# A change to a kernel

A Trainium2 kernel in raw Bass. Each change is traced through the code before it is run; then its result is given, and at the end why.

## The inputs

From the reference program:

~~~python
kernel_name = 'mk_metaformer_d2_conv_nhwc768_r4_4c4161'
~~~

The reference program's inputs, by name, type and shape:

~~~text
x: float32 [8, 16, 16, 192]
L0_conv_qkv_w: float32 [576, 192]
L0_conv_qkv_b: float32 [576]
L0_conv_proj_w: float32 [192, 192]
L0_conv_proj_b: float32 [192]
L0_conv_rel_pos_h: float32 [27, 16]
L0_conv_rel_pos_w: float32 [27, 16]
L0_ffn_in_weight: float32 [768, 192]
L0_ffn_in_bias: float32 [768]
L0_ffn_out_weight: float32 [768, 192]
L1_conv_w1: complex64 [4, 48, 48]
L1_conv_b1: complex64 [4, 48]
L1_conv_w2: complex64 [4, 48, 48]
L1_conv_b2: complex64 [4, 48]
L1_conv_Wb: float32 [192, 192]
L1_conv_bb: float32 [192]
L1_ffn_gate_w: float32 [8, 192]
L1_ffn_w1: float32 [8, 192, 768]
L1_ffn_b1: float32 [8, 768]
L1_ffn_w2: float32 [8, 768, 192]
L1_ffn_b2: float32 [8, 192]
~~~

## The kernel

This version passes the check below. Parts that the changes do not touch are left out, as marked.

~~~python
from contextlib import ExitStack
import concourse.bass as bass
from concourse import mybir
F32 = mybir.dt.float32
BF16 = mybir.dt.bfloat16
I32 = mybir.dt.int32
ALU = mybir.AluOpType
ACT = mybir.ActivationFunctionType
X = mybir.AxisListType.X
ds = bass.ds
P = 128
NIMG = 8
SIDE = 16
TOK = SIDE * SIDE
NTOK = NIMG * TOK
NT = NTOK // P
D = 192
C = 96
WS = 14
WIN = WS * WS
NH = 12
HD = 16
NPAIR = NH // 2
# ... lines 24 to 32 left out
HID = 768
HT = HID // P
FREQ = SIDE * (SIDE // 2 + 1)
FT = FREQ // 2
# ... lines 37 to 42 stand in the diff
MAX_AT = [range(3 * j, min(3 * j + 3, 20)) for j in range(7)] + [range(0)] * 3
def metaformer(nc, a, out):
    with ExitStack() as ctx:
        def sb(name, shape, dt=F32, stack=ctx):
            return stack.enter_context(nc.sbuf_tensor(name, shape, dt))
        def sem(name):
            return ctx.enter_context(nc.semaphore(name))
        def dram(name, shape, dt=F32):
            return nc.dram_tensor(name, shape, dt, kind="Internal").ap()
        ps = ctx.enter_context(nc.psum_tensor("ps", [P, 8, 512], F32))
        q_d = [dram(f"q_d{k}", (D, NTOK), dt) for k, dt in enumerate((F32, BF16))]
# ... lines 54 to 60 stand in the diff
        stat = sb("stat", [P, NT, 6])
        mv = sb("mv", [P, NT, 2])
        rstd = sb("rstd", [P, NT])
        att = ExitStack()
        v_all = sb("v_all", [P, 2 * NIMG + NIMG + 1, D], stack=att)
# ... lines 66 to 88 left out
        proj.close()
        rels = sb("rels", [84, 2, NTOK], stack=pre)
        lowr = sb("lowr", [84, 2, NTOK], BF16, stack=pre)
        pre.close()
# ... lines 93 to 155 stand in the diff
        s = {n: sem(n) for n in names.split()}
        from_one = ("xt1_ok q1_ok k1_ok k1_low v1_ok t1 k1_out0 k1_out1 o_ok t_exp pv o_out res t4 f_ps "
                    "a_x a_y2 a_out e_ys").split()
# ... lines 159 to 165 left out
        def rel_copies(eng, copy, r):
            kind = r % 2
            out_ = rels[:, kind, :].rearrange("p (b t) -> p b t", b=NIMG)
            for j in range(4):
                eng.wait_ge(s["rel_ps"], 4 * r + j + 1)
                bank = ps[0:84, 4 * kind + j, :]
                if kind == 0:
                    rows = bank.rearrange("p (r x) -> p r x", r=4)
# ... lines 174 to 189 left out
        def _(sp):
# ... lines 191 to 240 left out
            def max_rows(p, n):
                sp.wait_ge(s["m_row_ok"], 2 * p + 2)
                for e in range(2):
                    r = e * HALF + AUG - 1
                    row = qa[r:r + 1, n, :].rearrange("o (b t) -> o b t", b=NIMG)
                    for q in range(2):
                        sp.dma_start(row[:, :, 98 * q:98 * q + 98],
                                     mrow[16 * e + 8 * q:16 * e + 8 * q + 8, n, :]).then_inc(s["m_in"], 16)
                    row = qa[r:r + 1, n, :].rearrange("o (bp t) -> o bp t", bp=NIMG // 2)
                    for par in range(2):
                        sp.dma_start(row[:, :, TOK * par + WIN:TOK * par + TOK],
                                     erow[4 * e:4 * e + 4, n, HALF * par + 4:HALF * par + 64]).then_inc(s["m_in"], 16)
            keys_stored(sp)
            sp.wait_ge(s["q1_out"], 64)
            for k in range(2):
                sp.wait_ge(s[f"rel_out{k}"], 64)
            sp.wait_ge(s["c_low"], 6)
            load_pair(0, 0, 1)
# ... lines 259 to 264 stand in the diff
                    sp.wait_ge(s["m_ps"], 20 * p + 20)
                    load_pair(p + 2, n, 1)
                if rows:
                    max_rows(p + 1, 1 - n)
                sp.wait_ge(s["o_ok"], 1 + 2 * p + 2)
# ... lines 270 to 316 stand in the diff
                sp.wait_ge(s[f"sc{k}"], 16 * (NT // 2, NT // 2, NT)[k])
            for j in range(XB):
                sp.dma_start(xs[:, j, :], xs_d[j * P:(j + 1) * P, :]).then_inc(s[f"xs_in{j}"], 16)
            rounds = NTILE // XB - 1
            with sp.Fori(0, rounds) as it:
                for u in range(XB):
                    sp.wait_ge(s["e_ys"], 1 + XB * it + u + 1)
                    sp.dma_start(xs[:, u, :], xs_d[ds((XB + u) * P + it * (XB * P), P), :]
                                 ).then_inc(s[f"xs_in{u}"], 16)
            for j in range(XB * (rounds + 1), NTILE):
                sp.wait_ge(s["e_ys"], 1 + j - XB + 1)
                sp.dma_start(xs[:, j % XB, :], xs_d[j * P:(j + 1) * P, :]).then_inc(s[f"xs_in{j % XB}"], 16)
        @block.gpsimd
        def _(pool):
            done = [0]
# ... lines 332 to 342 left out
            def values(p, nbuf):
                for lo, hi, rows in ((0, 2 * NIMG, 98), (2 * NIMG, 3 * NIMG + 1, P)):
                    nc.gpsimd.tensor_copy(
                        vp[0:rows, nbuf, lo:hi, :, 0:HD],
                        v_all[0:rows, lo:hi, ds(p * 32, 32)].rearrange("p k (e d) -> p k e d", e=2)
                    ).then_inc(s["v_pair"], 1)
                    pool.wait_ge(s["v_pair"], p * 2 + (1 if lo == 0 else 2))
# ... lines 350 to 372 stand in the diff
            pool.wait_ge(s["g_slot"], 2)
            pool.wait_ge(s["g_n"], NT + 2)
            pool.wait_ge(s["slots_in"], 16)
            for k in range(2):
                for t in range(NT):
                    if k == 1 and t % (NT // 2) == 0:
                        pool.wait_ge(s["g_w2"], 2 * t // NT + 1)
                    nc.gpsimd.indirect_dma_start(
                        xs_d[:, :], bass.IndirectOffsetOnAxis(ap=slot_i[:, k, t:t + 1], axis=0),
                        xnm[:, t, :], None).then_inc(s["sc2" if k else f"sc{2 * t // NT}"], 16)
            pool.wait_ge(s["res_out"], 32)
            acc = out.rearrange("t p d -> (t p) d")
            for j in range(NTILE):
# ... lines 386 to 388 left out
                nc.gpsimd.indirect_dma_start(
                    acc, bass.IndirectOffsetOnAxis(ap=place_i[:, j % 2:j % 2 + 1], axis=0), ys[:, j % 2, :], None,
                    compute_op=ALU.add).then_inc(s["added"], 16)
            pool.wait_ge(s["added"], 16 * NTILE)
        @block.scalar
# ... lines 394 to 404 stand in the diff
                    copy(xt1[0:C, u, :, 0:TOK], ps[0:C, u, :].rearrange("p (c t) -> p c t", c=2), "xt1_ok")
                for u in range(2):
                    act.wait_ge(s["q1_ps"], 2 * it + u + 1)
                    copy(qt[:, :, ds(u * TOK + it * (2 * TOK), TOK)],
# ... lines 409 to 422 left out
            def exps(p, n, more):
                for tu in range(20):
# ... lines 425 to 428 left out
                    if tu < 4:
                        e, k = tu // 2, tu % 2
                        nc.scalar.activation(pte[:, e, k, :], ps[:, 2 + tu % 2, 0:NIMG * EDGE], ACT.Exp
                                             ).then_inc(s["t_exp"], 1)
                    else:
                        if tu % 2 == 0:
                            act.wait_ge(s["pv"], 1 + 10 * p + (j - 1 if j >= 4 else 0))
                        nc.scalar.activation(pt[:, (tu - 4) % 4, :], ps[0:98, 2 + tu % 2, 0:2 * WIN], ACT.Exp
                                             ).then_inc(s["t_exp"], 1)
            def turn_max(p, n):
                act.wait_ge(s["m_turned"], p + 1)
                nc.scalar.activation(mrow[:, n, :], ps[0:32, 4, 0:98], ACT.Copy).then_inc(s["m_row_ok"], 1)
                nc.scalar.activation(erow[:, n, :], ps[0:8, 4, P:2 * P], ACT.Copy).then_inc(s["m_row_ok"], 1)
            turn_max(0, 0)
            with act.Fori(0, NPAIR // 2 - 1) as it:
                for n in range(2):
# ... lines 445 to 479 stand in the diff
                for h in range(2):
                    act.wait_ge(s["e_h"], 2 * j + h + 1)
                    nc.scalar.activation(hs[:, 384 * h:384 * h + 384], ps[:, 1 + h, 0:384], ACT.Gelu
# ... lines 483 to 490 left out
            with act.Fori(0, (NTILE - 3) // XB) as it:
                for u in range(XB):
                    gelu(XB * it + u + 1)
                    turned(XB * it + u + 2)
            gelu(NTILE - 2)
            turned(NTILE - 1)
            gelu(NTILE - 1)
# ... lines 498 to 522 stand in the diff
                    normal(xn1[:, k // 2, k % 2:k % 2 + 1, :], it * 4 + k).then_inc(s["n1"], 1)
                for u in range(2):
                    dve.wait_ge(s["k1_ps"], 2 * it + u + 1)
                    dve.wait_ge(s[f"k1_out{u}"], 1 + it * 64)
                    nc.vector.tensor_scalar(kst[:, u, :, :], ps[0:C, 3:5, 0:KBLK], HD ** -0.5, None, ALU.mult
# ... lines 528 to 542 left out
            def copy(dst, src, done):
                nc.vector.tensor_copy(dst, src).then_inc(s[done], 1)
            for r in range(4):
# ... lines 546 to 551 left out
                if r >= 2:
                    dve.wait_ge(s[f"rel_out{r % 2}"], 32)
                copy(lowr[:, r % 2, :], rels[:, r % 2, :], "low_ok")
            def maxima(p, n, mu):
                dve.wait_ge(s["m_ps"], 20 * p + mu + 1)
                if mu < 16:
                    e, b = mu % 2, mu // 2
                    dst = negm[0:98, n, 16 * e + b:16 * e + b + 9:8]
                    src = ps[0:98, mu % 2, 0:2 * WIN].rearrange("p (q k) -> p q k", q=2)
                else:
                    e, hb = (mu - 16) // 2, mu % 2
                    dst = nege[:, n, 4 * e + 2 * hb:4 * e + 2 * hb + 2]
                    src = ps[:, mu % 2, :].rearrange("p (q k) -> p q k", q=2)
# ... lines 565 to 573 stand in the diff
                        for mu in MAX_AT[j]:
                            maxima(p + 1, 1 - n, mu)
# ... lines 576 to 580 left out
            with dve.Fori(0, NPAIR // 2 - 1) as it:
                for n in range(2):
# ... lines 583 to 632 stand in the diff
                ins.then_inc(s["gchain"], 1)
                if wait:
                    dve.wait_ge(s["gchain"], chain[0])
            def per8(v):
                return v.unsqueeze(2).broadcast_to([P, NT, NE])
            tt, red = nc.vector.tensor_tensor, nc.vector.tensor_reduce
            dve.wait_ge(s["moe_in"], 16 * 7)
            nc.vector.tensor_copy(xnm[:, :, D + 1], places[:]).then_inc(s["g_n"], 1)
# ... lines 641 to 660 left out
            link(nc.vector.tensor_scalar(v16["den"][:], v16["den"][:], 1e-9, None, ALU.add))
# ... lines 662 to 664 left out
            nc.vector.tensor_copy(xnm[:, :, D], v16["w1"][:]).then_inc(s["g_n"], 1)
# ... lines 666 to 672 left out
            link(nc.vector.tensor_copy(v8["cnt"][:], cum_et[:, :, NT - 1]))
            link(tt(cmp40[:], v8["cnt"][:].unsqueeze(2).broadcast_to([P, NE, 40]), step128[:], ALU.is_gt))
            link(red(v8["padded"][:], cmp40[:], X, ALU.add))
            link(nc.vector.tensor_scalar(v8["padded"][:], v8["padded"][:], float(P), None, ALU.mult))
            link(nc.vector.tensor_tensor_scan(v8["end"][:], ones[:, 0:NE], v8["padded"][:], 0.0, ALU.mult, ALU.add))
# ... lines 678 to 691 left out
            for k in range(2):
                half = slice(k * NT // 2, (k + 1) * NT // 2)
                dve.wait_ge(s[f"sc{k}"], 16 * NT // 2)
                nc.vector.tensor_copy(xnm[:, half, D], v16["w2"][:, half]).then_inc(s["g_w2"], 1)
# ... lines 696 to 724 left out
        def _(pe):
            mm = nc.tensor.matmul
            def two(dst, lhs, rhs):
                mm(dst, lhs(0)[0:C], rhs(0)[0:C], start=True, stop=False)
                return mm(dst, lhs(1), rhs(1), start=False, stop=True)
# ... lines 730 to 769 left out
            for r in range(4):
                gq, kind = r // 2, r % 2
                qi = qt[:, gq, :].rearrange("p (b t) -> p b t", b=NIMG)
                for j in range(4):
                    bank = 4 * kind + j
                    if r >= 2:
                        rel_done(pe, r - 2)
                    for q in range(4):
                        i = 4 * j + q
                        table = (relw if kind else relh)[:, i % WS, :]
                        dst = ps[0:84, bank, q * P:(q + 1) * P]
# ... lines 781 to 789 left out
            def max_unit(p, n, mu):
# ... lines 791 to 800 left out
                else:
                    e, hb = (mu - 16) // 2, mu % 2
                    for k in range(4):
                        b = 4 * hb + k
                        par, q = b % 2, k // 2
# ... lines 806 to 815 left out
                nc.tensor.transpose(ps[0:8, 4, P:2 * P], nege[:, n, :], ident[:]).then_inc(s["m_turned"], 1)
            def score_unit(p, n, tu):
# ... lines 818 to 821 left out
                bank = 2 + tu % 2
# ... lines 823 to 839 left out
            def product(p, n, w):
                pe.wait_ge(s["t_exp"], 1 + 20 * p + 2 * w + 2)
                if w < 2:
                    e = w
                    for k in range(2):
                        for par in range(2):
                            r = HALF * par + 32 * e
                            dst = ps[r:r + 32, 5 + k, :].rearrange("p (q t) -> p q t", q=2)[:, :, WIN:]
# ... lines 848 to 854 left out
                else:
                    b = w - 2
                    k, q, par = b // 4, (b // 2) % 2, b % 2
# ... lines 858 to 889 left out
            with pe.Fori(0, NPAIR // 2 - 1) as it:
                for n in range(2):
# ... lines 892 to 917 stand in the diff
                        pe.wait_ge(s["h_ok"], it * HT + m - 2)
                    two(ps[:, 2 + m % 3, :], lambda c: win[:, c, m * P:(m + 1) * P], lambda c: xt[:, c, :]
# ... lines 920 to 947 stand in the diff
                    for c in range(2):
                        for r in range(2):
# ... lines 950 to 986 stand in the diff
            both = g["both"][:].rearrange("p t e -> p (t e)")
            mm(ps[:, 3, 0:NT * NE], tri[:], both, start=True, stop=True).then_inc(s["g_rank"], 1)
            mm(ps[:, 4, 0:NT * NE], ones[:], both, start=True, stop=True).then_inc(s["g_rank"], 1)
# ... lines 990 to 997 left out
            def first(j):
# ... lines 999 to 1037 left out
def constants():
# ... lines 1039 to 1041 left out
    win = (w >= WS) * 1 + (h >= WS) * 2
# ... lines 1043 to 1067 left out
    dft = np.concatenate([spec.real, spec.imag], 1)[order].astype(np.float32)
# ... lines 1069 to 1071 left out
    idft = np.stack(inv, 1).astype(np.float32)
    j = np.arange(40, dtype=np.float32)
    scan0 = np.ones((P, NE, NT), np.float32)
# ... lines 1075 to 1109 left out
def layout(v):
# ... lines 1111 to 1122 left out
    def parts(z):
        return z.view(np.float32).reshape(z.shape + (2,))
    w1, w2 = parts(np.ascontiguousarray(v["L1_conv_w1"])), parts(np.ascontiguousarray(v["L1_conv_w2"]))
# ... lines 1126 to 1150 left out
~~~

## The check

Each version is built for the chip and then run in the instruction-level simulator with its race detector on. The run must end, and the outputs must be finite and agree with the reference within bounds. A version can fail by a data race, a semaphore race, a deadlock, NaN or inf, wrong values, a read of memory that it has not written, or a refusal by the build. The simulator fills memory that was never written with NaN and refuses most reads of bytes that still belong to an earlier tile.

## Change 1, to the kernel above

~~~diff
--- before.py
+++ after.py
@@ -37,6 +37,7 @@
 NE = 8
 NTILE = 39
 NSLOT = NTILE * P
+GROUPS = NT // 4
 DX = D + 2
 XB = 4
 BIG = -1.0e30
@@ -54,7 +55,6 @@
         k_d = [dram(f"k_d{k}", (D, KCOLS), dt) for k, dt in enumerate((F32, BF16))]
         rel_d = [[dram(f"rel{r}_d{k}", (NH * WS, NTOK), dt) for r in "hw"] for k, dt in enumerate((F32, BF16))]
         o_d = dram("o_d", (D, NTOK))
-        sum_d = dram("sum_d", (D, NTOK))
         xs_d = dram("xs_d", (NSLOT, DX))
         x = sb("x", [P, NT, D])
         ident = sb("ident", [P, P])
@@ -93,63 +93,74 @@
         pt = sb("pt", [98, 4, 2 * WIN], stack=att)
         pte = sb("pte", [P, 2, 2, NIMG * EDGE], stack=att)
         ot = sb("ot", [P, 2, 512], stack=att)
+        rsum = sb("rsum", [P, 2, 512], stack=att)
         att.close()
+        def memory(offset, end):
+            pos = [offset]
+            def place(name, shape, dt=F32):
+                t = nc.alloc_sbuf_tensor_at(name, shape, dt, offset=pos[0])
+                size = 4
+                for n in shape[1:]:
+                    size *= n
+                pos[0] += -(-size // 32) * 32
+                assert pos[0] <= end
+                return t
+            return place
         w1e = sb("w1e", [C + 1, NE, 2, HID])
         w2e = sb("w2e", [P, NE, HT, D])
         b2e = sb("b2e", [P, NE, D])
-        late = ExitStack()
-        ao = sb("ao", [C + 1, 2, 2, TOK], stack=late)
-        osum = sb("osum", [C, 2, 2, TOK], stack=late)
-        wproj = sb("wproj", [C + 1, 2, D], stack=late)
-        win = sb("win", [C + 1, 2, HID], stack=late)
-        wout = sb("wout", [P, HT, D], stack=late)
-        xn = sb("xn", [P, 4, D], stack=late)
-        xt = sb("xt", [C + 1, 2, 512], stack=late)
-        ht = sb("ht", [P, HT, 512], stack=late)
-        wb = sb("wb", [C + 1, 2, D], stack=late)
-        dft = sb("dft", [P, 2, 2 * FREQ], stack=late)
-        idft = sb("idft", [FT, 2, 2, TOK], stack=late)
-        aw1 = sb("aw1", [C, 2, 3, C], stack=late)
-        aw2 = sb("aw2", [C, 2, 2, 2, C], stack=late)
-        ab1 = sb("ab1", [C, 2, 2], stack=late)
-        ab2 = sb("ab2", [FT, 4 * C], stack=late)
-        xf = sb("xf", [C, 2, 2, 2, FREQ], stack=late)
-        y1 = sb("y1", [C, 2, 2, 2, FREQ], stack=late)
-        y2 = sb("y2", [FT, 2, 2, 4 * C], stack=late)
-        late.close()
-        xnm = sb("xnm", [P, NT, DX])
-        places = sb("places", [P, NT])
-        xtm = sb("xtm", [C, 2, 512])
-        gate = sb("gate", [C, 2, NE])
-        tri = sb("tri", [P, P])
-        ones = sb("ones", [P, P])
-        rev = sb("rev", [P, NT, NE])
-        step128 = sb("step128", [P, NE, 40])
-        g = {n: sb("g_" + n, [P, NT, NE]) for n in
+        up = memory(177152, 229376)
+        ao = up("ao", [C + 1, 2, NTOK])
+        wproj = up("wproj", [C + 1, 2, D])
+        win = up("win", [C + 1, 2, HID])
+        wout = up("wout", [P, HT, D])
+        xt = up("xt", [C + 1, 2, 512])
+        wb = up("wb", [C + 1, 2, D])
+        dft = up("dft", [P, 2, 2 * FREQ])
+        idft = up("idft", [FT, 2, 2, TOK])
+        aw1 = up("aw1", [C, 2, 3, C])
+        aw2 = up("aw2", [C, 2, 2, 2, C])
+        ab1 = up("ab1", [C, 2, 2])
+        ab2 = up("ab2", [FT, 4 * C])
+        down = memory(122048, 177152)
+        xn = down("xn", [P, 4, D])
+        xf = down("xf", [C, 2, 2, 2, FREQ])
+        y1 = down("y1", [C, 2, 2, 2, FREQ])
+        y2 = down("y2", [FT, 2, 2, 4 * C])
+        ht = down("ht", [P, HT, 512])
+        gate = down("gate", [C, 2, NE])
+        tri = down("tri", [P, P])
+        ones = down("ones", [P, P])
+        rev = down("rev", [P, NT, NE])
+        step128 = down("step128", [P, NE, 40])
+        scan0 = down("scan0", [P, NE, NT])
+        cmp40 = down("cmp40", [P, NE, 40])
+        tab_f = down("tab_f", [1, 40, NE])
+        texp = down("texp", [1, 40])
+        texp_i = down("texp_i", [1, 40], I32)
+        slot_i = down("slot_i", [P, 2, NT], I32)
+        places = down("places", [P, NT])
+        place_i = down("place_i", [P, 2], I32)
+        g = {n: down("g_" + n, [P, NT, NE]) for n in
              ("logit", "sub", "exp", "prob", "eq", "one1", "one2", "rest", "both", "tot", "cum", "slot", "t")}
-        v16 = {n: sb("v_" + n, [P, NT]) for n in ("max", "sum", "rsum", "m1", "k1", "m2", "k2", "den", "rden",
-                                                  "w1", "w2", "s1", "s2")}
-        v8 = {n: sb("e_" + n, [P, NE]) for n in ("cnt", "padded", "start", "end")}
-        scan0 = sb("scan0", [P, NE, NT])
-        cmp40 = sb("cmp40", [P, NE, 40])
-        tab_f = sb("tab_f", [1, 40, NE])
-        texp = sb("texp", [1, 40])
-        texp_i = sb("texp_i", [1, 40], I32)
-        slot_i = sb("slot_i", [P, 2, NT], I32)
-        xs = sb("xs", [P, XB, DX])
-        xst = sb("xst", [C + 1, 2, P])
-        hs = sb("hs", [P, HID])
-        hts = sb("hts", [P, HT, P])
-        ys = sb("ys", [P, 2, D])
-        yb = sb("yb", [P, D])
-        place_i = sb("place_i", [P, 2], I32)
+        v16 = {n: down("v_" + n, [P, NT]) for n in ("max", "sum", "rsum", "m1", "k1", "m2", "k2", "den", "rden",
+                                                    "w1", "w2", "s1", "s2")}
+        v8 = {n: down("e_" + n, [P, NE]) for n in ("cnt", "padded", "start", "end")}
+        xst = down("xst", [C + 1, 2, P])
+        xnm = memory(177152, 177152 + 4 * 2 * NTOK)("xnm", [P, NT, DX])
+        over_ht = memory(122048 + 4 * (4 * D + 2 * 4 * 2 * FREQ + 16 * C), 122048 + 34 * 1024)
+        xs = over_ht("xs", [P, XB, DX])
+        hs = over_ht("hs", [P, HID])
+        hts = over_ht("hts", [P, HT, P])
+        ys = over_ht("ys", [P, 2, D])
+        yb = over_ht("yb", [P, D])
         names = ("x_in w1_in w2_in w3_in "
-                 "stat_chain var_ok sd_ok rstd_ok ones_ok zero_ok "
+                 "stat_ok aggr_ok var_ok sd_ok rstd_ok ones_ok zero_ok "
                  "n1 t1 xt1_ok q1_ps k1_ps v1_ps q1_ok k1_ok v1_ok k1_out0 k1_out1 q1_out kp_out vset "
                  "rel_ps relh_ok relw_ok rel_out0 rel_out1 low_ok k1_low q1_low c_low q_zero "
                  "const_in lb0 lb1 lf0 lf1 v_pair vones "
-                 "m_ps m_red m_turned m_row_ok m_in t_ps t_exp pv o_ok o_out "
-                 "l_ao0 l_ao1 ao_r ao_ok p_ps res n4 t4 xt4_ok h_ps h_ok f_ps "
+                 "m_ps m_red m_turned m_row_ok m_in t_ps t_exp pv o_rec o_shuf o_ok o_out "
+                 "ao_in ao_last p_ps res n4 t4 xt4_ok h_ps h_ok f_ps "
                  "a_x a_xf a_p1 a_y1 a_p2 a_y2 a_out moe_in xz "
                  "gchain g_n g_t g_xt g_ps g_exp g_both g_rank g_slot g_tab g_w2 sc0 sc1 sc2 slots_in res_out "
                  "xs_in0 xs_in1 xs_in2 xs_in3 e_t e_xt e_h e_g e_ht e_hts e_y e_yb e_place e_ys added")
@@ -259,6 +270,13 @@
             load_pair(0, 0, 0)
             load_pair(1, 1, 1)
             load_pair(1, 1, 0)
+            for dst, name in ((wproj, "wproj"), (win, "win"), (wout, "wout"), (wb, "wb"), (dft, "dft"), (idft, "idft"),
+                              (ab1, "ab1")):
+                sp.dma_start(dst[:], a[name]).then_inc(s["w2_in"], 16)
+            sp.dma_start(aw1[:, :, 0:2, :], a["aw1"]).then_inc(s["w2_in"], 16)
+            sp.dma_start(aw2[:, :, 0, :, :], a["aw2"]).then_inc(s["w2_in"], 16)
+            sp.dma_start(aw2[:, :, 1, 1, :], a["aw2"][:, :, 0, :]).then_inc(s["w2_in"], 16)
+            sp.dma_start(ab2[:], a["ab2"].broadcast_to([FT, 4 * C])).then_inc(s["w2_in"], 16)
             max_rows(0, 0)
             def pair_step(p, n, more, rows=True):
                 if more:
@@ -270,47 +288,33 @@
                 for par in range(2):
                     for e in range(2):
                         r = HALF * par + 32 * e
-                        src = ot[r:r + 32, :, :].rearrange("p k t -> p (k t)").rearrange("p (bp t) -> p bp t", bp=4)
-                        for d, q in ((o_d, 0), (sum_d, 1)):
-                            dst = d[ds(HD * e + 2 * HD * p, HD), :].rearrange("p (bp t) -> p bp t", bp=4)
-                            sp.dma_start(dst[:, :, TOK * par:TOK * par + TOK],
-                                         src[16 * q:16 * q + 16]).then_inc(s["o_out"], 16)
+                        src = ot[r:r + HD, :, :].rearrange("p k t -> p (k t)").rearrange("p (bp t) -> p bp t", bp=4)
+                        if more:
+                            dst, done = o_d[ds(HD * e + 2 * HD * p, HD), :], "o_out"
+                        else:
+                            first = HD * e + 2 * HD * p - C
+                            dst, done = ao[first:first + HD, 1, :], "o_out"
+                        dst = dst.rearrange("p (bp t) -> p bp t", bp=4)
+                        sp.dma_start(dst[:, :, TOK * par:TOK * par + TOK], src).then_inc(s[done], 16)
                 if more:
                     load_pair(p + 2, n, 0)
             with sp.Fori(0, NPAIR // 2 - 1) as it:
                 for n in range(2):
                     pair_step(2 * it + n, n, True)
+            sp.wait_ge(s["o_out"], 1 + 64 * (NPAIR - 2))
+            sp.dma_start(ao[0:C, 0, :], o_d[0:C, :]).then_inc(s["ao_in"], 16)
+            sp.dma_start(ao[0:2 * HD, 1, :], o_d[C:C + 2 * HD, :]).then_inc(s["ao_in"], 16)
             pair_step(NPAIR - 2, 0, False)
             pair_step(NPAIR - 1, 1, False, False)
-            sp.wait_ge(s["o_out"], 1 + 16 * 8 * NPAIR)
-            for dst, name in ((wproj, "wproj"), (win, "win"), (wout, "wout"), (wb, "wb"), (dft, "dft"), (idft, "idft"),
-                              (ab1, "ab1")):
-                sp.dma_start(dst[:], a[name]).then_inc(s["w2_in"], 16)
-            sp.dma_start(aw1[:, :, 0:2, :], a["aw1"]).then_inc(s["w2_in"], 16)
-            sp.dma_start(aw2[:, :, 0, :, :], a["aw2"]).then_inc(s["w2_in"], 16)
-            sp.dma_start(aw2[:, :, 1, 1, :], a["aw2"][:, :, 0, :]).then_inc(s["w2_in"], 16)
-            sp.dma_start(ab2[:], a["ab2"].broadcast_to([FT, 4 * C])).then_inc(s["w2_in"], 16)
-            for u in range(2):
-                for c in range(2):
-                    sp.dma_start(ao[0:C, u, c, :], o_d[c * C:(c + 1) * C, u * TOK:(u + 1) * TOK]
-                                 ).then_inc(s[f"l_ao{u}"], 16)
-                    sp.dma_start(osum[:, u, c, :], sum_d[c * C:(c + 1) * C, u * TOK:(u + 1) * TOK]
-                                 ).then_inc(s[f"l_ao{u}"], 16)
-            with sp.Fori(1, NIMG // 2) as it:
-                for u in range(2):
-                    sp.wait_ge(s["p_ps"], 2 * it + u - 1)
-                    for c in range(2):
-                        for dst, d in ((ao[0:C, u, c, :], o_d), (osum[:, u, c, :], sum_d)):
-                            sp.dma_start(dst, d[c * C:(c + 1) * C, ds(u * TOK + it * (2 * TOK), TOK)]
-                                         ).then_inc(s[f"l_ao{u}"], 16)
+            sp.wait_ge(s["o_out"], 1 + 64 * NPAIR)
+            for dst, name in ((gate, "gate"), (tri, "tri"), (rev, "rev"), (step128, "step128"),
+                              (scan0, "scan0"), (tab_f, "tab_f"), (places, "places")):
+                sp.dma_start(dst[:], a[name]).then_inc(s["moe_in"], 16)
             for e in range(NE):
                 sp.dma_start(w1e[:, e, :, :], a["w1e"][:, e, :, :]).then_inc(s["w3_in"], 16)
                 sp.dma_start(w2e[:, e, :, :], a["w2e"][:, e, :, :]).then_inc(s["w3_in"], 16)
             sp.dma_start(b2e[:].rearrange("p e d -> p (e d)"), a["b2e"].broadcast_to([P, NE * D])).then_inc(s["w3_in"], 16)
             sp.wait_ge(s["res"], 1 + 3 * NT // 2)
-            for dst, name in ((gate, "gate"), (tri, "tri"), (rev, "rev"), (step128, "step128"),
-                              (scan0, "scan0"), (tab_f, "tab_f"), (places, "places")):
-                sp.dma_start(dst[:], a[name]).then_inc(s["moe_in"], 16)
             sp.dma_start(out[0:NT].rearrange("t p d -> p t d"), x[:]).then_inc(s["res_out"], 16)
             sp.dma_start(out[NT], a["free_rows"][:, 0:D]).then_inc(s["res_out"], 16)
             for k in range(3):
@@ -350,23 +354,24 @@
             pool.wait_ge(s["v1_ok"], 1 + 2 * NIMG + 1)
             values(0, 0)
             values(1, 1)
-            with pool.Fori(0, NPAIR // 2 - 1) as it:
-                for nbuf in range(2):
-                    pool.wait_ge(s["pv"], 1 + 20 * it + 10 * nbuf + 10)
-                    values(2 * it + 2 + nbuf, nbuf)
             lates = [0]
             def late_op(ins):
                 ins.then_inc(s["ones_ok"], 1)
                 lates[0] += 1
                 pool.wait_ge(s["ones_ok"], lates[0])
-            pool.wait_ge(s["o_ok"], 1 + 2 * NPAIR)
-            pool.wait_ge(s["o_out"], 1 + 16 * 8 * NPAIR)
-            late_op(nc.gpsimd.memset(ao[C:C + 1, :, :, :], 1.0))
+            pool.wait_ge(s["q1_out"], 64)
+            for k in range(2):
+                pool.wait_ge(s[f"rel_out{k}"], 64)
+            late_op(nc.gpsimd.memset(ao[C:C + 1, :, :], 1.0))
             late_op(nc.gpsimd.memset(xt[C:C + 1, :, :], 1.0))
             pool.wait_ge(s["w2_in"], 16 * 11)
             late_op(nc.gpsimd.tensor_scalar(aw1[:, :, 2, :], aw1[:, :, 1, :], -1.0, None, ALU.mult))
             late_op(nc.gpsimd.tensor_scalar(aw2[:, :, 1, 0, :], aw2[:, :, 0, 1, :], -1.0, None, ALU.mult))
-            pool.wait_ge(s["res"], 1 + 3 * NT // 2)
+            with pool.Fori(0, NPAIR // 2 - 1) as it:
+                for nbuf in range(2):
+                    pool.wait_ge(s["pv"], 1 + 20 * it + 10 * nbuf + 10)
+                    values(2 * it + 2 + nbuf, nbuf)
+            pool.wait_ge(s["o_out"], 1 + 64 * NPAIR)
             nc.gpsimd.memset(ones[:], 1.0).then_inc(s["xz"], 1)
             pool.wait_ge(s["xz"], 1)
             nc.gpsimd.memset(xst[C:C + 1, :, :], 1.0).then_inc(s["xz"], 1)
@@ -394,11 +399,13 @@
         def _(act):
             def copy(dst, src, done):
                 nc.scalar.activation(dst, src, ACT.Copy).then_inc(s[done], 1)
-            def deviation(n):
-                act.wait_ge(s["var_ok"], n)
-                nc.scalar.activation(rstd[:], rstd[:], ACT.Sqrt).then_inc(s["sd_ok"], 1)
+            parts = [0]
+            def deviation(lo, hi):
+                parts[0] += 1
+                act.wait_ge(s["var_ok"], parts[0])
+                nc.scalar.activation(rstd[:, lo:hi], rstd[:, lo:hi], ACT.Sqrt).then_inc(s["sd_ok"], 1)
             act.wait_ge(s["zero_ok"], 4)
-            deviation(1)
+            deviation(0, NT)
             with act.Fori(0, NIMG // 2) as it:
                 for u in range(2):
                     act.wait_ge(s["t1"], 1 + 2 * it + u + 1)
@@ -445,35 +452,45 @@
                     exps(2 * it + n, n, True)
             exps(NPAIR - 2, 0, True)
             exps(NPAIR - 1, 1, False)
-            deviation(2)
-            act.wait_ge(s["ones_ok"], 2)
-            with act.Fori(0, NIMG // 2) as it:
-                act.wait_ge(s["t4"], 1 + it + 1)
+            def turned_tokens(group):
+                act.wait_ge(s["t4"], 1 + group + 1)
                 for c in range(2):
                     copy(xt[0:C, c, :], ps[0:C, c, :], "xt4_ok")
+            def gelus(it):
                 for m in range(HT):
                     act.wait_ge(s["h_ps"], it * HT + m + 1)
                     if m == 0:
                         act.wait_ge(s["f_ps"], 1 + it * 2)
                     nc.scalar.activation(ht[:, m, :], ps[:, 2 + m % 3, :], ACT.Gelu).then_inc(s["h_ok"], 1)
-            deviation(3)
-            with act.Fori(0, NIMG // 2) as it:
-                act.wait_ge(s["t4"], 1 + 4 + it + 1)
-                for c in range(2):
-                    copy(xt[0:C, c, :], ps[0:C, c, :], "xt4_ok")
+            def spectrum(it):
                 for k in range(4):
                     act.wait_ge(s["a_x"], 1 + it * 4 + k + 1)
-                    copy(xf[:, k % 2, k // 2, :, :].rearrange("p r f -> p (r f)"), ps[0:C, 2 + k, 0:2 * FREQ], "a_xf")
+                    copy(xf[:, k // 2, k % 2, :, :].rearrange("p r f -> p (r f)"), ps[0:C, 2 + k, 0:2 * FREQ], "a_xf")
                 for k in range(4):
                     act.wait_ge(s["a_p1"], it * 4 + k + 1)
                     nc.scalar.activation(y1[:, k // 2, k % 2, :, :].rearrange("p i f -> p (i f)"),
                                          ps[0:C, 2 + k, 0:2 * FREQ], ACT.Relu,
                                          bias=ab1[:, k // 2, k % 2:k % 2 + 1]).then_inc(s["a_y1"], 1)
-            deviation(4)
-            for j in range(4):
-                act.wait_ge(s["g_t"], j + 1)
-                for c in range(2):
-                    copy(xtm[:, c, :], ps[0:C, c, :], "g_xt")
+            deviation(0, NT // 2)
+            act.wait_ge(s["ones_ok"], 2)
+            turned_tokens(0)
+            deviation(NT // 2, NT)
+            with act.Fori(0, GROUPS - 1) as it:
+                gelus(it)
+                turned_tokens(it + 1)
+            gelus(GROUPS - 1)
+            deviation(0, NT - 4)
+            turned_tokens(GROUPS)
+            deviation(NT - 4, NT)
+            with act.Fori(0, GROUPS - 1) as it:
+                spectrum(it)
+                turned_tokens(it + GROUPS + 1)
+            spectrum(GROUPS - 1)
+            deviation(0, NT - 4)
+            for j in range(GROUPS - 1):
+                turned_tokens(2 * GROUPS + j)
+            deviation(NT - 4, NT)
+            turned_tokens(3 * GROUPS - 1)
             act.wait_ge(s["gchain"], 3)
             nc.scalar.activation(g["exp"][:], g["sub"][:], ACT.Exp).then_inc(s["g_exp"], 1)
             def gelu(j):
@@ -498,25 +515,30 @@
         @block.vector
         def _(dve):
             def stats(t):
-                nc.vector.bn_stats(stat[:, ds(t, 1), :], x[:, ds(t, 1), :]).then_inc(s["stat_chain"], 1)
+                nc.vector.bn_stats(stat[:, ds(t, 1), :], x[:, ds(t, 1), :]).then_inc(s["stat_ok"], 1)
             mvf = mv[:].rearrange("p t k -> p (t k)")
             def normal(dst, t):
                 return nc.vector.tensor_scalar(dst, x[:, ds(t, 1), :], mvf[:, ds(t * 2, 1)], rstd[:, ds(t, 1)],
                                                ALU.subtract, ALU.mult)
-            def inv_std(n, eps):
-                dve.wait_ge(s["stat_chain"], 2 * NT * n - NT)
-                for t in range(NT):
-                    nc.vector.bn_aggr(mv[:, t, :], stat[:, t, :]).then_inc(s["stat_chain"], 1)
-                dve.wait_ge(s["stat_chain"], 2 * NT * n)
-                nc.vector.tensor_scalar(rstd[:], mv[:, :, 1], eps, None, ALU.add).then_inc(s["var_ok"], 1)
-                dve.wait_ge(s["sd_ok"], n)
-                nc.vector.reciprocal(rstd[:], rstd[:]).then_inc(s["rstd_ok"], 1)
-                dve.wait_ge(s["rstd_ok"], n)
+            parts, aggrs = [0], [0]
+            def variances(n, lo, hi, eps):
+                dve.wait_ge(s["stat_ok"], NT * (n - 1) + hi)
+                for t in range(lo, hi):
+                    nc.vector.bn_aggr(mv[:, t, :], stat[:, t, :]).then_inc(s["aggr_ok"], 1)
+                aggrs[0] += hi - lo
+                dve.wait_ge(s["aggr_ok"], aggrs[0])
+                nc.vector.tensor_scalar(rstd[:, lo:hi], mv[:, lo:hi, 1], eps, None, ALU.add).then_inc(s["var_ok"], 1)
+            def inv_std(lo, hi):
+                parts[0] += 1
+                dve.wait_ge(s["sd_ok"], parts[0])
+                nc.vector.reciprocal(rstd[:, lo:hi], rstd[:, lo:hi]).then_inc(s["rstd_ok"], 1)
+                dve.wait_ge(s["rstd_ok"], parts[0])
             nc.vector.memset(qa[:], 0.0).then_inc(s["q_zero"], 1)
             for t in range(NT):
                 dve.wait_ge(s["x_in"], 64)
                 stats(t)
-            inv_std(1, 1e-6)
+            variances(1, 0, NT, 1e-6)
+            inv_std(0, NT)
             with dve.Fori(0, NIMG // 2) as it:
                 dve.wait_ge(s["t1"], 1 + it * 2)
                 for k in range(4):
@@ -565,9 +587,13 @@
                 nc.vector.tensor_reduce(dst, src, X, ALU.max, negate=True).then_inc(s["m_red"], 1)
             def outputs(p, k):
                 dve.wait_ge(s["pv"], 1 + 10 * p + (6, 10)[k])
+                nc.vector.reciprocal(rsum[:, k, :], ps[:, 5 + k, :]).then_inc(s["o_rec"], 1)
+                dve.wait_ge(s["o_rec"], 2 * p + k + 1)
+                nc.vector.stream_shuffle(rsum[:, k, :], rsum[:, k, :], list(range(HD, 32)) * 2).then_inc(s["o_shuf"], 1)
+                dve.wait_ge(s["o_shuf"], 2 * p + k + 1)
                 if k == 0:
-                    dve.wait_ge(s["o_out"], 1 + 128 * p)
-                nc.vector.tensor_copy(ot[:, k, :], ps[:, 5 + k, :]).then_inc(s["o_ok"], 1)
+                    dve.wait_ge(s["o_out"], 1 + 64 * p)
+                nc.vector.tensor_tensor(ot[:, k, :], ps[:, 5 + k, :], rsum[:, k, :], ALU.mult).then_inc(s["o_ok"], 1)
             def pair(p, n, more):
                 for j in range(10):
                     if more:
@@ -583,50 +609,69 @@
                     pair(2 * it + n, n, True)
             pair(NPAIR - 2, 0, True)
             pair(NPAIR - 1, 1, False)
-            with dve.Fori(0, NIMG // 2) as it:
+            def onto_residual(t, bank, made):
+                xi = x[:, ds(t, 2), :]
+                nc.vector.tensor_tensor(xi, xi, ps[:, bank, 0:2 * D].rearrange("p (k d) -> p k d", k=2), ALU.add
+                                        ).then_inc(s["res"], 1)
+                dve.wait_ge(s["res"], 1 + made + 1)
+                for k in range(2):
+                    stats(t + k)
+            def normals(n):
+                for k in range(4):
+                    normal(xn[:, k:k + 1, :], n * 4 + k).then_inc(s["n4"], 1)
+            with dve.Fori(0, 2) as it:
                 for u in range(2):
-                    dve.wait_ge(s[f"l_ao{u}"], it * 64 + 64)
-                    nc.vector.reciprocal(osum[:, u], osum[:, u]).then_inc(s["ao_r"], 1)
-                    dve.wait_ge(s["ao_r"], 2 * it + u + 1)
-                    nc.vector.tensor_tensor(ao[0:C, u], ao[0:C, u], osum[:, u], ALU.mult).then_inc(s["ao_ok"], 1)
                     dve.wait_ge(s["p_ps"], 2 * it + u + 1)
-                    xi = x[:, ds(it * 4 + 2 * u, 2), :]
-                    nc.vector.tensor_tensor(xi, xi, ps[:, u, 0:2 * D].rearrange("p (k d) -> p k d", k=2), ALU.add
-                                            ).then_inc(s["res"], 1)
-                    dve.wait_ge(s["res"], 1 + 2 * it + u + 1)
-                    for k in range(2):
-                        stats(it * 4 + 2 * u + k)
-            def residual(first, base_res, it):
+                    onto_residual(it * 4 + 2 * u, 2 + u, 2 * it + u)
+            variances(2, 0, NT // 2, 1e-5)
+            for i in (4, 5):
+                dve.wait_ge(s["p_ps"], i + 1)
+                onto_residual(2 * i, 4 + i % 2, i)
+            inv_std(0, NT // 2)
+            normals(0)
+            for i in (6, 7):
+                dve.wait_ge(s["p_ps"], i + 1)
+                onto_residual(2 * i, 2 + i % 2, i)
+            variances(2, NT // 2, NT, 1e-5)
+            inv_std(NT // 2, NT)
+            def residual(ready, base_res, it):
                 for k in range(2):
-                    dve.wait_ge(s[first[0]], 1 + it * 2 + k + 1)
-                    xi = x[:, ds(it * 4 + 2 * k, 2), :]
-                    nc.vector.tensor_tensor(xi, xi, ps[:, first[1] + k, 0:2 * D].rearrange("p (k d) -> p k d", k=2), ALU.add
-                                            ).then_inc(s["res"], 1)
-                    dve.wait_ge(s["res"], 1 + base_res + it * 2 + k + 1)
-                    for q in range(2):
-                        stats(it * 4 + 2 * k + q)
-            inv_std(2, 1e-5)
-            with dve.Fori(0, NIMG // 2) as it:
-                dve.wait_ge(s["t4"], 1 + it)
-                for k in range(4):
-                    normal(xn[:, k:k + 1, :], it * 4 + k).then_inc(s["n4"], 1)
-                residual(("f_ps", 6), NT // 2, it)
-            inv_std(3, 1e-6)
-            with dve.Fori(0, NIMG // 2) as it:
-                dve.wait_ge(s["a_x"], 1 + it * 4)
-                for k in range(4):
-                    normal(xn[:, k:k + 1, :], it * 4 + k).then_inc(s["n4"], 1)
-                dve.wait_ge(s["w2_in"], 16 * 11)
+                    dve.wait_ge(s[ready], 1 + it * 2 + k + 1)
+                    onto_residual(it * 4 + 2 * k, 6 + k, base_res + it * 2 + k)
+            with dve.Fori(0, GROUPS - 1) as it:
+                dve.wait_ge(s["t4"], 1 + it + 1)
+                normals(it + 1)
+                residual("f_ps", NT // 2, it)
+            variances(3, 0, NT - 4, 1e-6)
+            inv_std(0, NT - 4)
+            dve.wait_ge(s["t4"], 1 + GROUPS)
+            normals(0)
+            residual("f_ps", NT // 2, GROUPS - 1)
+            variances(3, NT - 4, NT, 1e-6)
+            inv_std(NT - 4, NT)
+            def biases(it):
                 for k in range(4):
                     dve.wait_ge(s["a_p2"], it * 4 + k + 1)
                     nc.vector.tensor_tensor(y2[:, k // 2, k % 2, :], ps[0:FT, 2 + k, 0:4 * C], ab2[:], ALU.add
                                             ).then_inc(s["a_y2"], 1)
-                residual(("a_out", 6), NT, it)
-            inv_std(4, 1e-5)
-            dve.wait_ge(s["a_out"], 1 + NIMG)
-            for t in range(NT):
-                nc.vector.tensor_scalar(xnm[:, t, 0:D], x[:, t, :], mv[:, t, 0:1], rstd[:, t:t + 1],
-                                        ALU.subtract, ALU.mult).then_inc(s["g_n"], 1)
+            dve.wait_ge(s["w2_in"], 16 * 11)
+            with dve.Fori(0, GROUPS - 1) as it:
+                dve.wait_ge(s["a_x"], 1 + it * 4 + 4)
+                normals(it + 1)
+                biases(it)
+                residual("a_out", NT, it)
+            def token_rows(lo, hi):
+                for t in range(lo, hi):
+                    nc.vector.tensor_scalar(xnm[:, t, 0:D], x[:, t, :], mv[:, t, 0:1], rstd[:, t:t + 1],
+                                            ALU.subtract, ALU.mult).then_inc(s["g_n"], 1)
+            variances(4, 0, NT - 4, 1e-5)
+            biases(GROUPS - 1)
+            inv_std(0, NT - 4)
+            token_rows(0, NT - 4)
+            residual("a_out", NT, GROUPS - 1)
+            variances(4, NT - 4, NT, 1e-5)
+            inv_std(NT - 4, NT)
+            token_rows(NT - 4, NT)
             chain = [0]
             def link(ins, wait=True):
                 chain[0] += 1
@@ -892,26 +937,27 @@
                     pair(2 * it + n, n, True, it)
             pair(NPAIR - 2, 0, True, NPAIR // 2 - 1)
             pair(NPAIR - 1, 1, False, NPAIR // 2 - 1)
-            pe.wait_ge(s["w2_in"], 16 * 11)
-            pe.wait_ge(s["ones_ok"], 4)
-            pe.wait_ge(s["m_red"], 20 * NPAIR)
-            with pe.Fori(0, NIMG // 2) as it:
-                for u in range(2):
-                    pe.wait_ge(s["ao_ok"], 2 * it + u + 1)
-                    pe.wait_ge(s["res"], 1 + it * 2)
-                    for k in range(2):
-                        last = two(ps[:, u, k * D:(k + 1) * D], lambda c: ao[:, u, c, k * P:(k + 1) * P],
-                                   lambda c: wproj[:, c, :])
-                    last.then_inc(s["p_ps"], 1)
-            def turn(it, base_n, src):
-                pe.wait_ge(s["n4"], base_n + it * 4 + 4)
+            def project(i, bank):
+                for k in range(2):
+                    last = two(ps[:, bank, k * D:(k + 1) * D], lambda c: ao[:, c, ds(i * TOK + k * P, P)],
+                               lambda c: wproj[:, c, :])
+                last.then_inc(s["p_ps"], 1)
+            def turn(src):
                 for c in range(2):
                     for k in range(4):
                         last = nc.tensor.transpose(ps[0:C, c, k * P:(k + 1) * P], src[:, k, c * C:(c + 1) * C], ident[:])
-                return last
-            pe.wait_ge(s["res"], 1 + NT // 2)
-            with pe.Fori(0, NIMG // 2) as it:
-                turn(it, 0, xn).then_inc(s["t4"], 1)
+                last.then_inc(s["t4"], 1)
+            pe.wait_ge(s["w2_in"], 16 * 11)
+            pe.wait_ge(s["ones_ok"], 4)
+            pe.wait_ge(s["ao_in"], 32)
+            pe.wait_ge(s["o_out"], 1 + 64 * NPAIR)
+            for i in range(NIMG):
+                if i >= 4:
+                    pe.wait_ge(s["res"], 1 + i - 3)
+                project(i, 2 + i % 4)
+            def tokens_normal(group):
+                pe.wait_ge(s["n4"], group * 4 + 4)
+            def hidden_layer(it):
                 pe.wait_ge(s["xt4_ok"], it * 2 + 2)
                 for m in range(HT):
                     if m >= 3:
@@ -920,28 +966,49 @@
                         ).then_inc(s["h_ps"], 1)
                 pe.wait_ge(s["h_ok"], it * HT + HT)
                 pe.wait_ge(s["res"], 1 + NT // 2 + it * 2)
+            def output_layer(half):
+                for k in (2 * half, 2 * half + 1):
+                    for m in range(HT):
+                        last = mm(ps[:, 6 + half, (k % 2) * D:(k % 2 + 1) * D], ht[:, m, k * P:(k + 1) * P],
+                                  wout[:, m, :], start=(m == 0), stop=(m == HT - 1))
+                last.then_inc(s["f_ps"], 1)
+            tokens_normal(0)
+            turn(xn)
+            pe.wait_ge(s["res"], 1 + NT // 2)
+            with pe.Fori(0, GROUPS - 1) as it:
+                hidden_layer(it)
+                output_layer(0)
+                tokens_normal(it + 1)
+                turn(xn)
+                output_layer(1)
+            hidden_layer(GROUPS - 1)
+            output_layer(0)
+            tokens_normal(GROUPS)
+            turn(xn)
+            output_layer(1)
+            def forward(it):
+                pe.wait_ge(s["a_y2"], 1 + it * 4)
                 for k in range(4):
-                    for m in range(HT):
-                        last = mm(ps[:, 6 + k // 2, (k % 2) * D:(k % 2 + 1) * D], ht[:, m, k * P:(k + 1) * P],
-                                  wout[:, m, :], start=(m == 0), stop=(m == HT - 1))
-                    if k % 2 == 1:
-                        last.then_inc(s["f_ps"], 1)
-            pe.wait_ge(s["res"], 1 + NT)
-            with pe.Fori(0, NIMG // 2) as it:
-                turn(it, NT, xn).then_inc(s["t4"], 1)
-                for k in range(4):
-                    i, c = k // 2, k % 2
-                    pe.wait_ge(s["a_y2"], 1 + it * 4)
+                    c, i = k // 2, k % 2
                     for q in range(2):
                         last = mm(ps[0:C, 2 + k, 0:2 * FREQ], xn[:, 2 * i + q, c * C:(c + 1) * C], dft[:, q, :],
                                   start=(q == 0), stop=(q == 1))
                     last.then_inc(s["a_x"], 1)
-                pe.wait_ge(s["a_xf"], it * 4 + 4)
+            def layers(it):
                 for k in range(4):
                     c, part = k // 2, k % 2
+                    if part == 0:
+                        pe.wait_ge(s["a_xf"], it * 4 + 2 * c + 2)
                     dst = ps[0:C, 2 + k, 0:2 * FREQ]
                     mm(dst, aw1[:, c, part, :], xf[:, c, :, 0, :], start=True, stop=False)
                     mm(dst, aw1[:, c, (2, 0)[part], :], xf[:, c, :, 1, :], start=False, stop=True).then_inc(s["a_p1"], 1)
+                pe.wait_ge(s["xt4_ok"], 2 * GROUPS + it * 2 + 2)
+                pe.wait_ge(s["res"], 1 + NT + it * 2)
+                for k in range(4):
+                    for c in range(2):
+                        rows = C + c
+                        mm(ps[:, 6 + k // 2, (k % 2) * D:(k % 2 + 1) * D], xt[0:rows, c, k * P:(k + 1) * P],
+                           wb[0:rows, c, :], start=(c == 0), stop=False)
                 pe.wait_ge(s["a_y1"], it * 4 + 4)
                 for k in range(4):
                     i, f = k // 2, k % 2
@@ -950,37 +1017,39 @@
                             last = mm(ps[0:FT, 2 + k, c * 2 * C:(c + 1) * 2 * C], y1[:, c, r, i, f * FT:(f + 1) * FT],
                                       aw2[:, c, r, :, :], start=(r == 0), stop=(r == 1))
                     last.then_inc(s["a_p2"], 1)
-                pe.wait_ge(s["xt4_ok"], 8 + it * 2 + 2)
-                pe.wait_ge(s["res"], 1 + NT + it * 2)
-                for i in range(2):
-                    pe.wait_ge(s["a_y2"], 1 + it * 4 + 2 * i + 2)
-                    for q in range(2):
-                        dst = ps[:, 6 + i, q * D:(q + 1) * D]
-                        for c in range(2):
-                            rows = C + c
-                            mm(dst, xt[0:rows, c, (2 * i + q) * P:(2 * i + q + 1) * P], wb[0:rows, c, :],
-                               start=(c == 0), stop=False)
-                        for f in range(2):
-                            for r in range(2):
-                                last = mm(dst, idft[:, f, r, q * P:(q + 1) * P],
-                                          y2[:, i, f, :].rearrange("p (c r d) -> p c r d", c=2, r=2)[:, :, r, :],
-                                          start=False, stop=(f == 1 and r == 1))
-                    last.then_inc(s["a_out"], 1)
+            def inverse(it):
+                for k in range(4):
+                    i, q = k // 2, k % 2
+                    if q == 0:
+                        pe.wait_ge(s["a_y2"], 1 + it * 4 + 2 * i + 2)
+                    for f in range(2):
+                        for r in range(2):
+                            last = mm(ps[:, 6 + i, q * D:(q + 1) * D], idft[:, f, r, q * P:(q + 1) * P],
+                                      y2[:, i, f, :].rearrange("p (c r d) -> p c r d", c=2, r=2)[:, :, r, :],
+                                      start=False, stop=(f == 1 and r == 1))
+                    if q == 1:
+                        last.then_inc(s["a_out"], 1)
+            pe.wait_ge(s["h_ok"], GROUPS * HT)
+            with pe.Fori(0, GROUPS - 1) as it:
+                forward(it)
+                layers(it)
+                tokens_normal(GROUPS + 1 + it)
+                turn(xn)
+                inverse(it)
+            forward(GROUPS - 1)
+            layers(GROUPS - 1)
+            inverse(GROUPS - 1)
             pe.wait_ge(s["moe_in"], 16 * 7)
             pe.wait_ge(s["xz"], 2)
-            for j in range(4):
+            pe.wait_ge(s["a_y2"], 1 + NT)
+            for j in range(GROUPS):
                 pe.wait_ge(s["g_n"], 4 * j + 4)
-                pe.wait_ge(s["g_xt"], 2 * j)
-                for c in range(2):
-                    for k in range(4):
-                        last = nc.tensor.transpose(ps[0:C, c, k * P:(k + 1) * P], xnm[:, 4 * j + k, c * C:(c + 1) * C],
-                                                   ident[:])
-                last.then_inc(s["g_t"], 1)
-                pe.wait_ge(s["g_xt"], 2 * j + 2)
+                turn(xnm[:, 4 * j:4 * j + 4, :])
+                pe.wait_ge(s["xt4_ok"], 4 * GROUPS + 2 * j + 2)
                 for k in range(4):
                     t = 4 * j + k
                     for c in range(2):
-                        last = mm(ps[:, 2, t * NE:(t + 1) * NE], xtm[:, c, k * P:(k + 1) * P], gate[:, c, :],
+                        last = mm(ps[:, 2, t * NE:(t + 1) * NE], xt[0:C, c, k * P:(k + 1) * P], gate[:, c, :],
                                   start=(c == 0), stop=(c == 1))
                     last.then_inc(s["g_ps"], 1)
             pe.wait_ge(s["g_both"], 1)
~~~

### Trace

1. Hunks in order.
   - `GROUPS = NT // 4` = 4; `sum_d` goes; `rsum` [P,2,512] is added.
   - Late tensors get fixed addresses: `up` from 177152, `down` from 122048, `xnm` over `ao`, and `xs`, `hs`, `hts`, `ys`, `yb` over `ht`.
   - Semaphores `stat_ok`, `aggr_ok`, `o_rec`, `o_shuf`, `ao_in` come in; `l_ao*`, `ao_r`, `ao_ok`, `g_xt` usage goes.
   - SP: late weights load before `max_rows(0, 0)`; outputs go to `o_d` or straight to `ao`; `moe_in` and `w3_in` loads move up.
   - Pool: `ao` and `xt` ones rows and the `aw1`/`aw2` negations move before the pair loop.
   - ACT: `deviation(lo, hi)`; `turned_tokens`, `gelus`, `spectrum`.
   - DVE: split statistics, normalisation in `outputs`, projection residuals in new banks, later stages pipelined.
   - PE: `project(i, bank)` over banks 2 to 5, `turn`, `hidden_layer`, `output_layer`, `forward`, `layers`, `inverse`, gate through `xt`.

2. Space of `up`, bytes: ao 16384, wproj 1536, win 6144, wout 4608, xt 4096, wb 1536, dft 2304, idft 4096, aw1 2304, aw2 3072, ab1 32, ab2 1536. The sum is 47648, below 52224. `xnm` takes 16*194*4 = 12416 of the 16384 bytes of `ao`.

3. Space of `down`: xn 3072, xf 4608, y1 4608, y2 6144, so `ht` starts at +18432. The `over_ht` offset is 4*(768+2304+1536) = 18432, the same. Its five tensors total 3104+3072+3072+1536+768 = 11552, inside the 12288 of `ht`. The gate tables after `ht` add about 15 KB; the arena of 55104 holds them.

4. Do early writes to `up` hit live data? SP has waited for `q1_out`, `rel_out0/1` and `c_low` before the weight loads. Which attention tensors end below 177152 lies in left-out lines; this stays undecided.

5. `outputs`: the shuffle mask `list(range(HD, 32)) * 2` has 32 entries and gives rows 0 to 15 and 16 to 31 of each quadrant the reciprocals from rows 16 to 31, where the old code took its sums (`src[16 * q:...]`, q=1). Chain: `o_rec` 2p+k+1, then `o_shuf` 2p+k+1, then the multiply. It has one PSUM and one SBUF input, which the Vector engine takes.

6. `o_out` counts: four DMAs a pair, 64. For pair p, `o_out` >= 1+64p frees `ot`. SP waits 1+256 before copying `o_d` into `ao`, so pairs 0 to 3 are stored. Pair 4 gives first = 128-96 = 32, so rows 32 to 63 of chunk 1; pair 5 gives rows 64 to 95; the load fills rows 0 to 31. All 96 rows are covered, and PE waits for `ao_in` 32 and `o_out` 1+384.

7. Projection, PE side. `project(i, 2 + i % 4)` writes:
   - i=0 bank 2, i=1 bank 3, i=2 bank 4, i=3 bank 5,
   - i=4 bank 2, i=5 bank 3, i=6 bank 4, i=7 bank 5.
   For i >= 4 it waits `res` >= 1 + i - 3: i=4 needs residual 0 done, i=6 needs residuals 0 to 2 done.

8. Projection, DVE side. `onto_residual(it * 4 + 2 * u, 2 + u, 2 * it + u)` under `Fori(0, 2)` reads:
   - i=0 bank 2, i=1 bank 3, i=2 bank 2, i=3 bank 3.
   Then `onto_residual(2 * i, 4 + i % 2, i)` for i = 4, 5 reads banks 4 and 5, and `2 + i % 2` for i = 6, 7 reads banks 2 and 3. Is some offset hidden in the call? The body uses `ps[:, bank, 0:2 * D]` directly, and token index 2i matches PE's image i. The banks agree only for i = 0 and 1.

9. What orders the accesses? For i=2 DVE waits `p_ps` >= 3 and reads bank 2. PE's project(4) writes bank 2 once `res` >= 2, which residual 0 alone supplies; its increment makes `p_ps` 5. DVE's read for i=2 waits for 3 only, and PE's write for i=4 does not wait for residual 2. Neither is behind the other: after residual 0, DVE still runs two stats, residual 1 and two stats, while PE is free to write bank 2.

10. Likewise DVE reads bank 3 for i=3 on `p_ps` >= 4, while project(5) needs only `res` >= 3, met by residual 1. DVE reads bank 4 for i=4 on `p_ps` >= 5, while project(6) writes bank 4 on `res` >= 4, met by residual 2. The Trainium skill's page "PSUM — Partial Sum Buffer" states that a TensorE write and a VectorE read of one bank and quadrant at once collide, and asks for guarding by bank. No semaphore does that here.

11. Values are also wrong: residual 2 adds the bank 2 contents, image 0 or image 4, never image 2 in bank 4. That corrupts `x`, finitely. No deadlock follows: every `p_ps` and `res` count is reached, since the counts do not depend on the banks.

12. Remaining stages briefly. `output_layer(half)` and `residual` both use 6+k. `turn` uses banks 0 and 1, matched by `turned_tokens`. `forward` uses k = 2c+i into bank 2+k, and `spectrum` copies to `xf[:, k // 2, k % 2]`, consistent with `layers`. `biases` reads banks 2 to 5 as `a_p2` was produced. The `xt4_ok` targets 2*GROUPS+2it+2 and 4*GROUPS+2j+2 match two copies a group.

13. Weighing: the bank disagreement is certain in the printed lines. It gives both unordered PE write / DVE read pairs on banks 2, 3 and 4 and wrong sums. The race detector meets the unordered pair during the run, before outputs are compared. The forecast is a data race on PSUM, with wrong values as the next candidate. The unseen attention layout adds a smaller risk.

Verdict before the run: it fails with a data race (chance of passing: 4 in 100).

### Result

The version failed with a data race.

~~~text
PsumBankConflict: PSUM bank conflict (core 0): DVE READ(ps) and the earlier PE WRITE(ps) both use PSUM bank 2, partitions 0-31, and nothing orders them: the earlier instruction is PE instruction #1298 and engine DVE is only synchronized with PE instructions through #1290.
Prior Instruction I-4591 :  PE Matmult out=[dt.float32@ps_set+1216:[[4096, 128], [1, 192]]] in=[dt.float32@wproj_50_set+192:[[384, 97], [1, 192]], dt.float32@ao_49_set+3200:[[4096, 97], [1, 128]]] start_tensor_calc=False stop_tensor_calc=True tile_size=(128, 128) tile_position=(0, 0)  update:S[p_ps]++1
Current Instruction I-2270 : DVE TensorTensor out=[dt.float32@x_set:R[DVE_tmp_2277][[3072, 128], [1, 384]]] in=[dt.float32@x_set:R[DVE_tmp_2277][[3072, 128], [1, 384]], dt.float32@ps_set+1024:[[4096, 128], [1, 384]]] op=AluOpType.add  update:S[res]++1
~~~

## Trying a fix

Steps 7 to 9 found it: PE #1298 is `project(4)`, whose `ps_set+1024` half-bank the DVE add for i=2 reads while ordered only through #1290. The `res` targets of PE suit `2 + i % 4`, so the DVE banks must follow it; the reads for i=3 to 7 carry the same slip.

A second slip stands in `layers`: both halves of bank 6 (and 7) stay open until `inverse`. The `start` for k=1 clears the written-bits of k=0 in that bank, so the `start=False` product in `inverse` overwrites the `wb` part of k=0. The Trainium skill's page "PSUM — Partial Sum Buffer" allows `start` only on the first matmul there. Setting it for even k alone keeps both groups.

~~~diff
--- before.py
+++ after.py
@@ -620,17 +620,16 @@
                 for k in range(4):
                     normal(xn[:, k:k + 1, :], n * 4 + k).then_inc(s["n4"], 1)
-            with dve.Fori(0, 2) as it:
-                for u in range(2):
-                    dve.wait_ge(s["p_ps"], 2 * it + u + 1)
-                    onto_residual(it * 4 + 2 * u, 2 + u, 2 * it + u)
+            for i in range(4):
+                dve.wait_ge(s["p_ps"], i + 1)
+                onto_residual(2 * i, 2 + i % 4, i)
             variances(2, 0, NT // 2, 1e-5)
             for i in (4, 5):
                 dve.wait_ge(s["p_ps"], i + 1)
-                onto_residual(2 * i, 4 + i % 2, i)
+                onto_residual(2 * i, 2 + i % 4, i)
             inv_std(0, NT // 2)
             normals(0)
             for i in (6, 7):
                 dve.wait_ge(s["p_ps"], i + 1)
-                onto_residual(2 * i, 2 + i % 2, i)
+                onto_residual(2 * i, 2 + i % 4, i)
             variances(2, NT // 2, NT, 1e-5)
             inv_std(NT // 2, NT)
@@ -1009,5 +1008,5 @@
                         rows = C + c
                         mm(ps[:, 6 + k // 2, (k % 2) * D:(k % 2 + 1) * D], xt[0:rows, c, k * P:(k + 1) * P],
-                           wb[0:rows, c, :], start=(c == 0), stop=False)
+                           wb[0:rows, c, :], start=(c == 0 and k % 2 == 0), stop=False)
                 pe.wait_ge(s["a_y1"], it * 4 + 4)
                 for k in range(4):
~~~

DVE reads image i from the bank PE wrote, and `project(i)` waits for residual i-4, the last reader of that bank. The counts of `p_ps`, `res` and `stat_ok` stay as they were. In `layers` the odd half finds its bits cleared by the even half's `start` and overwrites. The remaining risk is a hidden fault in the fixed addresses over left-out attention tensors, or in the later pipelined stages, none of which has run yet. Chance of passing: 73 in 100.

The patched version stopped with an error in the simulator.

~~~text
RuntimeError: I-4775: start=False matmul into ps outside an open accumulation group in that PSUM bank (none started, already stopped, or the data belongs to another group): missing start=True?
~~~

### A second try, on top of the first

The run ends without the bank conflict of the first message, so that fault no longer shows; the patch to `start` fell short. The message names I-4775, a `start=False` matmul outside an open group, without its operands. Either candidate comes from that patch: in `layers` k=1 has no start of its own, and in `inverse` the `stop=True` of q=0 ends the group before q=1. Two halves of one bank cannot stay open together, with one `start` or with two, while the `stop=True` of q=0 ends the group before q=1. A repair can finish the even half before the odd half starts. The odd `wb` products therefore move into `inverse`, after the even half stops. They read `xt`, which ACT overwrites in `turned_tokens` once `t4` rises, so `turn(xn)` has to follow `inverse(it)`. The even halves keep their early place.

~~~diff
--- before.py
+++ after.py
@@ -1004,9 +1004,9 @@
                 pe.wait_ge(s["xt4_ok"], 2 * GROUPS + it * 2 + 2)
                 pe.wait_ge(s["res"], 1 + NT + it * 2)
-                for k in range(4):
+                for k in (0, 2):
                     for c in range(2):
                         rows = C + c
                         mm(ps[:, 6 + k // 2, (k % 2) * D:(k % 2 + 1) * D], xt[0:rows, c, k * P:(k + 1) * P],
-                           wb[0:rows, c, :], start=(c == 0 and k % 2 == 0), stop=False)
+                           wb[0:rows, c, :], start=(c == 0), stop=False)
                 pe.wait_ge(s["a_y1"], it * 4 + 4)
                 for k in range(4):
@@ -1022,4 +1022,9 @@
                     if q == 0:
                         pe.wait_ge(s["a_y2"], 1 + it * 4 + 2 * i + 2)
+                    else:
+                        for c in range(2):
+                            rows = C + c
+                            mm(ps[:, 6 + i, D:2 * D], xt[0:rows, c, k * P:(k + 1) * P],
+                               wb[0:rows, c, :], start=(c == 0), stop=False)
                     for f in range(2):
                         for r in range(2):
@@ -1033,7 +1038,7 @@
                 forward(it)
                 layers(it)
+                inverse(it)
                 tokens_normal(GROUPS + 1 + it)
                 turn(xn)
-                inverse(it)
             forward(GROUPS - 1)
             layers(GROUPS - 1)
~~~

Each half of banks 6 and 7 now starts, accumulates and stops before its neighbour starts. `t4` rises only after the last read of `xt`, and its count is unchanged. No deadlock is expected: `inverse(it)` needs `biases(it)`, which needs only `a_x` and `a_p2`, and ACT reaches `turned_tokens` after `spectrum(it)`. The gate stage and the buffers over `ht` have not been shown to run yet, which is the main remaining risk. Chance of passing: 80 in 100.

The patched version passed the check.

The patched version passed the check (it was not run on a chip), and its bank numbers cure the mismatch. No run tested the order in `layers` alone. "whose `ps_set+1024` half-bank" is inexact: PE #1298 is the last matmul of `project(4)` and writes 192 columns from +1216, while the DVE read takes 384 columns from +1024, which is both halves. "Either candidate comes from that patch" is wrong: the `stop=True` before q=1 in `inverse` stands in the change. Given up are `turn(xn)` before `inverse(it)` and the early odd `wb` products.

## Why change 1 failed

The case turns on one rule: a bank read by one engine must be the bank whose fill the awaited count reports, and its next fill must wait for that read. The Trainium skill's PSUM page adds that one bank and quadrant takes one engine at a time, and that an overlap raises a hardware error.

Before the change both sides used bank `u`. The vector engine waited `p_ps` >= 2 * it + u + 1, and the tensor engine waited `res` >= 1 + it * 2, so both banks had been read before they were refilled. A chip would be harmed even without an overlap: images 2 to 7 are read from the wrong banks (not run).

The second rule is about open groups. By the same page a `start` clears the written bits of the whole bank in the quadrants it writes, so two starts with both halves open lose the first half's `wb` part. The page allows one `start` for disjoint columns, so "cannot stay open together, with one `start` or with two" is too strong for a chip. The simulator refused that version; finishing one half before the next starts satisfies both.

The trace in hindsight. The forecast was right, and steps 7 to 9 decided it. Step 13's list of banks 2, 3 and 4 leaves out bank 5: `project(7)` waits for `res` >= 5, while the read for image 5 waits for `p_ps` >= 6. Step 11's wrong values follow from the code but were not reached by the run; the patched version has neither fault. Step 12 missed a likely fault in banks 6 and 7, where the second half's `wb` product starts a group while the first half's is open. The change's own form of it was never run: the first try altered its `start`, and the simulator then refused a `start=False` matmul. Step 4 rested on left-out lines; the patched version passed with those addresses as they were.

To carry over. When a change rotates PSUM banks on the producing engine, tabulate for every index the bank written and the bank read, and check that the wait guarding reuse counts the read of that same bank. When it moves matmuls earlier, list the groups left open in each bank as well.
